# A change to a kernel

A Trainium2 kernel in raw Bass. Each change is traced through the code before it is run; then its result is given, and at the end why.

## The inputs

From the reference program:

~~~python
kernel_name = 'mk_xattn_ffn_d2_seqx_r8_188b6d'
~~~

The reference program's inputs, by name, type and shape:

~~~text
x: float32 [4, 256, 256]
itok_BxS_13_99985: int32 [4, 256]
ctx_2048: float32 [4, 256, 256]
L0_ffn_Wq: float32 [256, 256]
L0_ffn_Wk: float32 [256, 256]
L0_ffn_Wv: float32 [256, 256]
L0_ffn_Wo: float32 [256, 256]
L0_ffn_w_ln1: float32 [256]
L0_ffn_w_ln2: float32 [256]
L0_ffn_Wr: float32 [8, 256]
L0_ffn_Wg: float32 [8, 512, 256]
L0_ffn_Wu: float32 [8, 512, 256]
L0_ffn_Wd: float32 [8, 256, 512]
L1_xattn_w: float32 [256]
L1_xattn_u: float32 [256]
L1_ffn_w1: float32 [1024, 256]
L1_ffn_w2: float32 [256, 1024]
~~~

## The kernel

This version passes the check below. Parts that the changes do not touch are left out, as marked.

~~~python
import concourse.bass as bass
from concourse import mybir
from contextlib import ExitStack
def mixed_block_kernel(nc, x, ids, ctx_t, wqkv_t, wo_t, wr_t, wexp, ln1, ln2, ln2_col, decay, decay_row, bonus, w1_t, w2_t, out):
    F = mybir.dt.float32
    R = mybir.dt.float32r
    BF = mybir.dt.bfloat16
    I32 = mybir.dt.int32
    U32 = mybir.dt.uint32
    ALU = mybir.AluOpType
    ACT = mybir.ActivationFunctionType
    AX = mybir.AxisListType.X
    P = 128
# ... lines 14 to 16 left out
    NT = N // P
    B = 4
    S = N // B
    TB = S // P
    NE_A = ctx_t.shape[1]
    H = 16
    HD = D // H
# ... lines 24 to 35 left out
    with ctx:
        base = ctx.enter_context(ExitStack())
        def sb(scope, name, shape, dt=F):
# ... lines 39 to 115 left out
        xn_b = sb(scope_q, "xn_b", [P, 2, D])
        scope_q.close()
        yc = sb(base, "yc", [P, YB, 2, D])
        hc = sb(base, "hc", [P, 2, D])
# ... lines 120 to 129 left out
        w1_raw = we_hi[:, WE:WE + KC * F1].bitcast(F)
        w2_raw = we_hi[:, WE + KC * F1:WE + KC * F1 + FC * D].bitcast(F)
# ... lines 132 to 150 left out
        v_aug = sb(scope_b, "v_aug", [P, 2, TB, H, 2 * HD])
        junk = sb(scope_b, "junk", [P, 4, 3 * P], BF)
        negmax = sb(scope_b, "negmax", [P, 2, TB, H])
# ... lines 154 to 159 left out
        q_pack = (q_pack0, q_pack2, q_pack1, q_pack0)
        k_pack = (k_pack0, k_pack2, k_pack1, k_pack0)
# ... lines 162 to 204 left out
        bank = [ctx.enter_context(nc.psum_tensor(f"bank{i}", [P, 512], F)) for i in range(8)]
        qk_dram = nc.dram_tensor("qk_dram", (B, 2, 2, P, KC * S), F, kind="Internal").ap()
        xn_dram = nc.dram_tensor("xn_dram", (N, D), F, kind="Internal").ap()
        y_dram = nc.dram_tensor("y_dram", (NSLOT * P, D), F, kind="Internal").ap()
# ... lines 209 to 215 left out
        consts = sem("consts")
# ... lines 217 to 240 left out
        a_u_in = sem("a_u_in")
# ... lines 242 to 245 left out
        a_lo2_in = sem("a_lo2_in")
# ... lines 247 to 250 left out
        a_y_in = sem("a_y_in")
        a_x = sem("a_x")
        b_xn = sem("b_xn")
        b_tr = sem("b_tr")
# ... lines 255 to 259 left out
        pack_in = [sem(f"pack_in{b}") for b in range(B)]
        pack_ones = sem("pack_ones")
        b_v = sem("b_v")
        b_vaug = sem("b_vaug")
        s_done = sem("s_done")
        max_done = sem("max_done")
# ... lines 266 to 312 left out
        c_ev = sem("c_ev")
        c_pq = sem("c_pq")
        c_ytr = sem("c_ytr")
        c_ln = sem("c_ln")
        c_guess = sem("c_guess")
        d_inv_h = sem("d_inv_h")
        d_inv_g = sem("d_inv_g")
        d_deq_h = sem("d_deq_h")
        d_hr = sem("d_hr")
        d_htr = sem("d_htr")
        d_htc = sem("d_htc")
        d_up = sem("d_up")
        d_gelu = sem("d_gelu")
        d_gr = sem("d_gr")
        d_gtr = sem("d_gtr")
        d_gtc = sem("d_gtc")
        d_down = sem("d_down")
        d_out = sem("d_out")
        out_done = [sem(f"out_done{i}") for i in range(2)]
# ... lines 332 to 350 stand in the diff
            b, hp = m // HP, m % HP
            return b - 1 if b >= 1 and hp == at else None
        def quad_at(m):
            g = m // 2 - 1
            return g if m % 2 == 0 and 0 <= g < NP // 2 else None
        KEY_BANK = [4, 5, 7, 3]
        EXP_BANK = [6, 2, 6, 2]
        def values_of(b):
            return ctx_sb[:, :, b * S:(b + 1) * S]
        def wo_turned(m, k):
            return hc[:, m, k * P:(k + 1) * P]
        def keys_of(b):
            return bank[KEY_BANK[b]][:, :].rearrange("p (k t) -> p k t", k=KC)
        @block.sync
        def _(sp):
            xv = x.rearrange("(i p) d -> p i d", p=P)
            sp.dma_start(x_sb[:, 0:2, :], xv[:, 0:2, :]).then_inc(in_x[0], 16)
            sp.dma_start(ctx_sb[:, :, :], ctx_t.rearrange("(k p) e f -> p k (e f)", p=P)).then_inc(in_ctx, 16)
            sp.dma_start(ids_sb[:, :], ids).then_inc(in_small, 16)
            sp.dma_start(x_sb[:, 2:NT, :], xv[:, 2:NT, :]).then_inc(in_x[1], 16)
            for dst, src in ((ln1_sb, ln1), (ln2_row, ln2.to_broadcast([P, D])), (ln2_sb, ln2_col), (decay_sb, decay), (w_row, decay_row), (bonus_sb, bonus)):
                sp.dma_start(dst[:, :], src).then_inc(in_small, 16)
            sp.dma_start(wqkv[:, :, :], wqkv_t.rearrange("(k p) n -> p k n", p=P)).then_inc(in_attn_w, 16)
            sp.dma_start(wo[:, :, :], wo_t.rearrange("(k p) n -> p k n", p=P)).then_inc(in_attn_w, 16)
            sp.dma_start(wr[:, :, :], wr_t.rearrange("(k p) n -> p k n", p=P)).then_inc(in_attn_w, 16)
            sp.dma_start(w1_raw.rearrange("p (k n) -> p k n", k=KC), w1_t.rearrange("k p n -> p k n")).then_inc(in_ffn_w, 16)
            sp.dma_start(w2_raw.rearrange("p (k n) -> p k n", k=FC), w2_t.rearrange("k p n -> p k n")).then_inc(in_ffn_w, 16)
            def load_expert(e):
                r = e % RING
                sp.dma_start(we_lo[:, r * WE:(r + 1) * WE].bitcast(F), wexp[e]).then_inc(in_expert[r], 16)
            for e in range(RING - 1):
                load_expert(e)
            def load_pack(b):
                sp.wait_ge(parts_out[b], 32)
# ... lines 385 to 397 stand in the diff
                    sp.dma_start(qk_dram[b, qk].rearrange("l p (k n) -> p l k n", k=KC),
                                 qk_parts[:, qk, :, :, :].bitcast(F)).then_inc(parts_out[b], 16)
# ... lines 400 to 406 stand in the diff
                sp.dma_start(xn_dram[i * P:(i + 1) * P, :], x2_n[:, i % 2, :]).then_inc(xn_out[i % 2], 16)
            store_parts(0)
            load_pack(0)
            store_parts(1)
            load_pack(1)
            store_parts(2)
            store_max(0)
            load_pack(2)
            store_parts(3)
            store_max(1)
            load_pack(3)
            store_max(2)
            for i in range(TB):
                store_x2(i)
            sp.wait_ge(st_done, 2 * H)
            load_expert(RING - 1)
            store_max(3)
            for i in range(TB, 2 * TB):
                store_x2(i)
            for i in range(2 * TB, NT):
                store_x2(i)
            sp.wait_ge(route_pos, 1)
            for e in range(RING, NE):
                done = sp.value_load(incl_i[0:1, e - RING:e - RING + 1], min_val=0, max_val=NSLOT)
                sp.wait_ge(m_y, done + 1)
                load_expert(e)
            for i in range(NT):
                sp.wait_ge(d_out, i + 1)
                sp.dma_start(out[i * P:(i + 1) * P, :], x_out[:, i % 2, :]).then_inc(out_done[i % 2], 16)
            for u in range(2):
                sp.wait_ge(out_done[u], 16 * (NT // 2))
        @block.gpsimd
        def _(pool):
# ... lines 440 to 451 left out
            g.affine_select(out=ident[:, :], in_=ident[:, :], compare_op=ALU.not_equal, fill=1.0,
                            base=0, pattern=[[-1, P]], channel_multiplier=1).then_inc(consts, 1)
# ... lines 454 to 469 left out
            g.iota(thresh[:, :, :], pattern=[[0, NE], [P, NT]], base=0, channel_multiplier=0,
                   allow_small_or_imprecise_dtypes=True)
            g.iota(iota_s[:, :, :], pattern=[[1, NSE], [0, NE]], base=0, channel_multiplier=0,
                   allow_small_or_imprecise_dtypes=True)
            g.iota(tok_no[:, :], pattern=[[P, NT]], base=0, channel_multiplier=1,
                   allow_small_or_imprecise_dtypes=True)
            link(g.iota(t_row[:, :, :], pattern=[[0, KC], [1, S]], base=0, channel_multiplier=0,
                        allow_small_or_imprecise_dtypes=True))
            g.affine_select(out=t_row[:, :, :], in_=t_row[:, :, :], compare_op=ALU.not_equal, fill=0.0,
                            base=-1, pattern=[[1, KC], [0, S]], channel_multiplier=1)
            g.affine_select(out=ident_b[:, :], in_=ident_b[:, :], compare_op=ALU.not_equal, fill=1.0,
                            base=0, pattern=[[-1, P]], channel_multiplier=1)
            g.affine_select(out=earlier[:, :], in_=earlier[:, :], compare_op=ALU.is_gt, fill=0.0,
                            base=0, pattern=[[1, P]], channel_multiplier=-1)
            for c in (0, 2):
                g.affine_select(out=causal_t[:, c * P:(c + 1) * P], in_=causal_t[:, c * P:(c + 1) * P],
                                compare_op=ALU.is_ge, fill=-BIG, base=0, pattern=[[1, P]], channel_multiplier=-1)
            link(g.affine_select(out=causal[:, P:2 * P], in_=causal[:, P:2 * P], compare_op=ALU.is_ge,
                                 fill=-BIG, base=0, pattern=[[-1, P]], channel_multiplier=1))
# ... lines 489 to 494 stand in the diff
                last = g.tensor_scalar(wqkv[:, k, :], wqkv[:, k, :], ln1_sb[:, k:k + 1], 1.0, ALU.mult, ALU.mult)
            last.then_inc(wqkv_scaled, 1)
            for k in range(KC):
                last = g.tensor_scalar(wr[:, k, :], wr[:, k, :], ln2_sb[:, k:k + 1], 1.0, ALU.mult, ALU.mult)
            last.then_inc(wr_scaled, 1)
            for i in range(NT):
                pool.wait_ge(a_y_in, i + 1)
                link(g.tensor_tensor(x_sb[:, i, :], x_sb[:, i, :], a_y[:, i % 2, 0, :], ALU.add))
                g.tensor_tensor(x_sb[:, i, :], x_sb[:, i, :], a_y[:, i % 2, 1, :], ALU.add).then_inc(a_x, 1)
                pool.wait_ge(stats_in[1], i + 1)
                g.tensor_scalar(rs_tmp[:, 1, i, 0:1], mv[:, 1, i, 1:2], EPS, 1.0, ALU.add, ALU.mult)
                link(g.tensor_scalar(rs_tmp[:, 1, i, 1:2], mv[:, 1, i, 1:2], 1.0 + EPS, EPS * EPS, ALU.mult, ALU.add))
                g.tensor_tensor(rs_b[:, i, :], rs_tmp[:, 1, i, 0:2], neghalf[:, :], ALU.pow).then_inc(rstd_in[1], 1)
# ... lines 508 to 513 stand in the diff
                r = e % RING
                hi = we_hi[:, r * WE:(r + 1) * WE]
                lo = we_lo[:, r * WE:(r + 1) * WE]
                pool.wait_ge(in_expert[r], 16 * (e // RING + 1))
                link(g.tensor_scalar(hi, lo.bitcast(F), 1.0, 0.0, ALU.mult, ALU.add))
                g.tensor_tensor(lo, lo.bitcast(F), hi.bitcast(F), ALU.subtract).then_inc(split_done, 1)
            for m in range(NP + HP):
                bt = ep_batch(m, EP_WO)
                if bt is not None:
                    tiles = slice(bt * TB, (bt + 1) * TB)
                    pool.wait_ge(stats_in[2], TB * (bt + 1))
                    link(g.tensor_scalar(rs_tmp[:, 2, tiles, 1], rs_tmp[:, 2, tiles, 1], EPS, 1.0, ALU.add, ALU.mult))
                    g.tensor_tensor(rs[:, 2, tiles], rs_tmp[:, 2, tiles, 1], neghalf[:, :], ALU.pow).then_inc(rstd_in[2], 1)
            pool.wait_ge(route_tok, 1)
            for u in range(2):
                pool.wait_ge(xn_out[u], 16 * (NT // 2))
            for s in range(NSLOT):
                if s >= GATHERS:
                    pool.wait_ge(xg_in[s % GATHERS], 16 * (s // GATHERS))
                g.indirect_dma_start(xg[:, s, :], None, xn_dram,
# ... lines 534 to 550 left out
            def c_times_v(b):
# ... lines 552 to 554 left out
                if b >= 2:
                    pool.wait_ge(c_ytr, TB * (b - 1))
# ... lines 557 to 589 left out
        def _(act):
# ... lines 591 to 617 left out
            def b_high(m):
# ... lines 619 to 622 left out
                a.activation(qk_parts[:, qk, 0, :, :], bank[7][:, :].rearrange("p (k n) -> p k n", k=KC),
                             ACT.Copy, scale=(HD ** -0.5 if qk == 0 else 1.0)).then_inc(b_hi, 1)
# ... lines 625 to 628 left out
            for i in range(NT):
                act.wait_ge(a_u_in, i + 1)
                a.activation(a_sig[:, i % 2, :], a_u[:, i % 2, :], ACT.Silu).then_inc(a_sig_in, 1)
                if i >= 4:
                    b_high(i - 4)
                act.wait_ge(a_tr2, i + 1)
                if i >= 2:
                    act.wait_ge(a_down, 2 * (i - 1))
                a.activation(a_acthi[:, i % 2, :, :].rearrange("p k n -> p (k n)"), bank[5][:, 0:D],
                             ACT.Copy).then_inc(a_hi2_in, 1)
                if i + 1 < NT:
                    a_share(i + 1)
                if i + 2 < NT:
                    a_first(i + 2)
                a_shares2(i)
                if i >= 2:
                    b_turned(i - 2)
            b_high(4)
            b_high(5)
            def v_copy(b):
                act.wait_ge(b_v, b + 1)
# ... lines 650 to 656 stand in the diff
                act.wait_ge(nm_tr, b + 1)
                if b >= 1:
                    act.wait_ge(nm_in[b - 1], 32)
                a.activation(negmax_t[:, :], bank[EP_Z][0:H, 0:S], ACT.Copy, scale=-1.0).then_inc(nm_row, 1)
            act.wait_ge(wo_tr, 1)
            a.activation(hc[:, :, :].rearrange("p m n -> p (m n)"), bank[4][:, :], ACT.Copy).then_inc(wo_turned_in, 1)
            act.wait_ge(wc_mm, 1)
            a.activation(wc[:, :, :].rearrange("p k e -> p (k e)"), bank[5][:, 0:KC * NE], ACT.Copy).then_inc(wc_in, 1)
            nm_copy(0)
            b_turned(6)
            b_turned(7)
            for m in range(NP + HP):
                b, hp = m // HP, m % HP
                if m < NP:
                    for n in (2 * m, 2 * m + 1):
                        act.wait_ge(st_done, n + 1)
                        if n >= E_RING:
                            act.wait_ge(av_done, n - E_RING + 1)
                        a.activation(E_sb[:, n % E_RING, :], bank[4 + n % 2][:, 0:3 * P], ACT.Exp).then_inc(exp_done, 1)
                if m in NM_AT:
                    nm_copy(NM_AT[m])
                if m in P_AT:
                    b_high(P_AT[m])
                bt = ep_batch(m, EP_HT)
                if bt is not None:
# ... lines 682 to 688 stand in the diff
                gidx = quad_at(m)
                if gidx is not None:
                    act.wait_ge(av_done, 4 * (gidx + 1))
                    if gidx >= 4:
                        act.wait_ge(ep_ot, gidx // 4)
                    a.activation(o_t[:, gidx % 4, :], bank[6][:, 0:S], ACT.Copy).then_inc(o_copied, 1)
            act.wait_ge(gate_d, 1)
            a.activation(gate[:, 1, :], gate[:, 0, :], ACT.Exp).then_inc(gate_e, 1)
            def m_xhigh(s):
                act.wait_ge(m_tr, s + 1)
                if s >= 2:
                    act.wait_ge(m_u, s - 1)
                a.activation(xg_hi[:, s % 2, :, :].rearrange("p k n -> p (k n)"), bank[0][:, 0:D],
                             ACT.Copy).then_inc(m_xhi, 1)
            def m_silu(s):
                act.wait_ge(m_g, s + 1)
                a.activation(sil[:, s % 2, :], bank[1 + s % 2][:, :], ACT.Silu).then_inc(m_sil, 1)
            def m_ahigh(s):
                act.wait_ge(m_at, s + 1)
                a.activation(act_hi[:, s % 2, :, :].rearrange("p k n -> p (k n)"), bank[5][:, :],
# ... lines 709 to 732 left out
            def c_exp(b):
                act.wait_ge(c_tr, TB * (b + 1))
                if b >= 2:
                    act.wait_ge(c_ytr, TB * (b - 1))
# ... lines 737 to 791 left out
        def _(dve):
# ... lines 793 to 798 left out
            def stats(kind, i, src):
                link(v.bn_stats(stat6[:, i % 2, :], src))
                v.bn_aggr(mv[:, kind, i, :], stat6[:, i % 2, :]).then_inc(stats_in[kind], 1)
            def normalise(dst, kind, i, src, factor=None):
                return v.tensor_scalar(dst, src, mv[:, kind, i, 0:1],
# ... lines 804 to 816 left out
            for k in range(KC):
                dve.wait_ge(ctx_hi_in, k + 1)
                v.tensor_tensor(ctx_lo[:, k, :], ctx_sb[:, k, :], ctx_hi[:, k, :].bitcast(F), ALU.subtract)\
# ... lines 820 to 834 left out
            def a_low(i):
                dve.wait_ge(a_hi_in, i + 1)
                v.tensor_tensor(a_lo[:, i % 2, :, :].rearrange("p k n -> p (k n)"), bank[4][:, 0:D],
                                a_hi[:, i % 2, :, :].rearrange("p k n -> p (k n)").bitcast(F), ALU.subtract)\
                    .then_inc(a_lo_in, 1)
            def a_select(i):
# ... lines 841 to 848 left out
                last.then_inc(a_u_in, 1)
# ... lines 850 to 855 left out
            def a_low2(i):
                dve.wait_ge(a_hi2_in, i + 1)
                v.tensor_tensor(a_actlo[:, i % 2, :, :].rearrange("p k n -> p (k n)"), bank[5][:, 0:D],
                                a_acthi[:, i % 2, :, :].rearrange("p k n -> p (k n)").bitcast(F), ALU.subtract)\
                    .then_inc(a_lo2_in, 1)
            def a_others(i):
# ... lines 862 to 867 left out
                last.then_inc(a_y_in, 1)
# ... lines 869 to 877 left out
            def b_low(m):
                qk = m % 2
                dve.wait_ge(b_hi, m + 1)
                v.scalar_tensor_tensor(qk_parts[:, qk, 1, :, :], bank[7][:, :].rearrange("p (k n) -> p k n", k=KC),
                                       HD ** -0.5 if qk == 0 else 1.0, qk_parts[:, qk, 0, :, :].bitcast(F),
                                       ALU.mult, ALU.subtract).then_inc(b_lo, 1)
            def quantise(step):
                j = step // 3
                raw, dst = ((w1_raw, w1q), (w2_raw, w2q))[j]
                if step % 3 == 0:
                    link(v.tensor_scalar(raw, raw, wscale[:, j:j + 1], MAGIC, ALU.mult, ALU.add))
                elif step % 3 == 1:
                    link(v.tensor_scalar(raw, raw, MAGIC + 1.0, MAGIC - 1.0, ALU.min, ALU.max))
                else:
                    last = v.tensor_scalar(dst[:, :, :].rearrange("p k n -> p (k n)"), raw, MAGIC, None, ALU.subtract)
                    if j == 1:
                        last.then_inc(w_quant, 1)
            def row_max(m):
                b, h = where(m)
                dve.wait_ge(s_done, m + 1)
                if h == 0 and b >= 2:
                    dve.wait_ge(nm_tr, b - 1)
                for t in range(TB):
                    keys = (t + 1) * P
                    last = v.tensor_tensor_reduce(
                        out=junk[:, m % 4, t * P:t * P + keys], in0=row_banks(m // 2)[h % 2][:, t * P:t * P + keys],
# ... lines 904 to 909 stand in the diff
                stats(0, i, x_sb[:, i, :])
            a_select(0)
            for i in range(4, NT):
                stats(0, i, x_sb[:, i, :])
            for i in range(NT):
                a_gate(i)
                if i + 2 < NT:
# ... lines 917 to 922 stand in the diff
                if i >= 4:
                    b_low(i - 4)
                if i + 1 < NT:
                    a_select(i + 1)
                if i + 2 < NT:
                    a_low(i + 2)
                if i >= 1:
                    b_stats(i - 1)
                if i == 1:
                    dve.wait_ge(in_ffn_w, 32)
                    v.tensor_reduce(wabs[:, 0:1], w1_raw, AX, ALU.add, apply_absolute_value=True)
                    v.tensor_reduce(wabs[:, 1:2], w2_raw, AX, ALU.add, apply_absolute_value=True).then_inc(w_abs_in, 1)
                if i == 2:
                    dve.wait_ge(w_tot, 1)
                    link(v.tensor_scalar(wmean[:, :], bank[7][:, 0:2], 1.0 / (F1 * D), EPS, ALU.mult, ALU.max))
                    v.reciprocal(wscale[:, :], wmean[:, :]).then_inc(w_scale_in, 1)
                if 0 <= i - QUANT_AT < 3:
                    if i == QUANT_AT:
# ... lines 941 to 964 stand in the diff
                tiles = slice(bt * TB, (bt + 1) * TB)
                v.tensor_tensor(logit[:, tiles, :], bank[EP_Z][:, 0:TB * NE].rearrange("p (t e) -> p t e", t=TB),
                                ratio[:, 1, tiles].unsqueeze(2).to_broadcast([P, TB, NE]), ALU.mult).then_inc(ep_bsc, 1)
            def ep_norm(bt):
                dve.wait_ge(ep_ot, bt + 1)
                for t, src in enumerate((bank[EP_X], bank[EP_Y])):
                    o = src[:, :].rearrange("p (h c) -> p h c", h=H)
                    last = v.reciprocal(rden[:, t, :], o[:, :, HD])
                link(last)
                for t, src in enumerate((bank[EP_X], bank[EP_Y])):
                    o = src[:, :].rearrange("p (h c) -> p h c", h=H)
                    v.tensor_tensor(h_tok[:, t, :].rearrange("p (h d) -> p h d", h=H), o[:, :, 0:HD],
                                    rden[:, t, :].unsqueeze(2).to_broadcast([P, H, HD]), ALU.mult).then_inc(ep_h, 1)
            def ep_add(bt):
                dve.wait_ge(ep_wo, TB * (bt + 1))
                tiles = range(bt * TB, (bt + 1) * TB)
                both = res[:, bt * TB:(bt + 1) * TB, :].rearrange("p t d -> p (t d)")
                link(v.tensor_tensor(both, bank[EP_X][:, :], both, ALU.add))
                for i in tiles:
# ... lines 984 to 991 left out
            def ep_rms(bt):
                dve.wait_ge(rstd_in[2], bt + 1)
                for i in range(bt * TB, (bt + 1) * TB):
# ... lines 995 to 998 left out
            def ep_top(bt):
                dve.wait_ge(ep_lg, bt + 1)
                tiles = range(bt * TB, (bt + 1) * TB)
                both = logit[:, bt * TB:(bt + 1) * TB, :].rearrange("p t e -> p (t e)")
                link(v.tensor_tensor(both, bank[EP_Y][:, 0:TB * NE], both, ALU.add))
                for i in tiles:
                    last = v.max(top8[:, i, :], logit[:, i, :])
                link(last)
                for i in tiles:
                    last = v.max_index(top8i[:, i, :], top8[:, i, :], logit[:, i, :])
                last.then_inc(ep_lgc, 1)
            def split_piece(e, j):
                if j == 0:
                    dve.wait_ge(in_expert[e], 16)
                piece = slice(e * WE + j * WE // W_PIECES, e * WE + (j + 1) * WE // W_PIECES)
                link(v.tensor_copy(we_hi[:, piece], we_lo[:, piece].bitcast(F)))
                low = v.tensor_tensor(we_lo[:, piece], we_lo[:, piece].bitcast(F), we_hi[:, piece].bitcast(F),
                                      ALU.subtract)
                if j == W_PIECES - 1:
                    low.then_inc(split_done, 1)
            for m in range(NP + HP):
                for at, piece in ((EP_BASE, ep_scale), (EP_OT, ep_norm), (EP_WO, ep_top), (EP_WO, ep_add),
                                  (EP_RMS, ep_rms)):
                    bt = ep_batch(m, at)
                    if bt is not None and (bt < B - 1 or at < EP_WO or piece is ep_top):
# ... lines 1024 to 1031 stand in the diff
                for e, at in enumerate(SPLIT_AT):
                    if 0 <= m - at < W_PIECES:
                        split_piece(e, m - at)
            dve.wait_ge(ep_lgc, B)
            for c in range(2):
                last = v.tensor_copy(sel_f[:, c, :], top8i[:, :, c])
            link(last)
            for c in range(2):
                last = v.tensor_tensor(onehot[:, c, :, :], iota_e[:, :, :],
                                       sel_f[:, c, :].unsqueeze(2).to_broadcast([P, NT, NE]), ALU.is_equal)
            link(last)
            v.tensor_tensor(picked[:, 0:NT, :], onehot[:, 0, :, :], onehot[:, 1, :, :], ALU.add).then_inc(picked_in, 1)
            dve.wait_ge(ranks, 1)
            counts = bank[1][:, NT * NE:(NT + 1) * NE]
            link(v.tensor_tensor(cmp_e[:, :, :], thresh[:, :, :], counts.unsqueeze(2).to_broadcast([P, NE, NT]),
                                 ALU.is_lt))
            link(v.tensor_reduce(nslot[:, :], cmp_e[:, :, :], AX, ALU.add))
            link(v.tensor_tensor_scan(incl[:, :], nslot[:, :], zero8[:, :], 0.0, ALU.add, ALU.add))
            link(v.tensor_tensor(rowbase[:, :], incl[:, :], nslot[:, :], ALU.subtract))
            link(v.scalar_tensor_tensor(rank[:, :, :], rowbase[:, :].unsqueeze(1).to_broadcast([P, NT, NE]), float(P),
# ... lines 1052 to 1088 left out
            def m_xlow(s):
                dve.wait_ge(m_xhi, s + 1)
                v.tensor_tensor(xg_lo[:, s % 2, :, :].rearrange("p k n -> p (k n)"), bank[0][:, 0:D],
                                xg_hi[:, s % 2, :, :].rearrange("p k n -> p (k n)").bitcast(F), ALU.subtract)\
                    .then_inc(m_xlo, 1)
            def m_alow(s):
                dve.wait_ge(m_ahi, s + 1)
                v.tensor_tensor(act_lo[:, s % 2, :, :].rearrange("p k n -> p (k n)"), bank[5][:, :],
                                act_hi[:, s % 2, :, :].rearrange("p k n -> p (k n)").bitcast(F), ALU.subtract)\
# ... lines 1098 to 1200 left out
        def _(pe):
            t_ = nc.tensor
            def mm3(dst, l_hi, l_lo, r_hi, r_lo, start, stop):
                t_.matmul(dst, l_hi, r_hi, start=start, stop=False)
                t_.matmul(dst, l_hi, r_lo, start=False, stop=False)
                return t_.matmul(dst, l_lo, r_hi, start=False, stop=stop)
            def transpose_d(dst, src, chunks=KC, idt=None):
                for k in range(chunks):
                    last = t_.transpose(dst[:, k * P:(k + 1) * P], src[:, k * P:(k + 1) * P],
# ... lines 1210 to 1217 left out
            def a_first(i):
                pe.wait_ge(a_h_in, i + 1)
                if i == 0:
                    pe.wait_ge(consts, 1)
# ... lines 1222 to 1224 left out
            def a_upper(i, c):
# ... lines 1226 to 1228 left out
                if i >= 1:
                    pe.wait_ge(a_u_in, i)
# ... lines 1231 to 1236 left out
            def a_lower(i, c):
                pe.wait_ge(a_lo2_in, i + 1)
                if i >= 1:
                    pe.wait_ge(a_y01 if c == 0 else a_y_in, i)
                a_product(i, c, a_acthi, a_actlo, bank[2 + c][:, :]).then_inc(a_down, 1)
            def b_turn(i):
                pe.wait_ge(b_xn, i + 1)
                if i >= 1:
                    pe.wait_ge(b_ht, i)
                transpose_d(bank[6], xn_b[:, i % 2, :]).then_inc(b_tr, 1)
            def b_product(n):
                b, qk = n // 2, n % 2
                if n == 0:
                    pe.wait_ge(wqkv_scaled, 1)
                    pe.wait_ge(w_scale_in, 1)
                else:
                    pe.wait_ge(b_lo, n)
                pe.wait_ge(b_ht, TB * (b + 1))
                for m in range(KC):
                    for k in range(KC):
                        last = t_.matmul(bank[7][:, m * S:(m + 1) * S],
# ... lines 1258 to 1263 stand in the diff
                a_upper(0, c)
            for i in range(NT):
                if i + 1 < NT:
                    a_upper(i + 1, 0)
# ... lines 1268 to 1286 stand in the diff
                        last = t_.matmul(bank[EP_X][:, t * D:(t + 1) * D], h_t[:, k, b * S + t * P:b * S + (t + 1) * P],
                                         wqkv[:, k, 2 * D:3 * D], start=(k == 0), stop=(k == KC - 1))
                last.then_inc(b_v, 1)
            def max_rows(b):
                pe.wait_ge(max_done, H * (b + 1))
                if b == 0:
                    pe.wait_ge(b_lo, 6)
                elif b == 1:
                    pe.wait_ge(b_lo, 2 * B)
                else:
                    pe.wait_ge(ep_htc, b - 1)
# ... lines 1298 to 1322 stand in the diff
                    pe.wait_ge(nm_in[b], 32)
                if r >= 1:
                    pe.wait_ge(exp_done, 2 * r)
# ... lines 1326 to 1332 stand in the diff
                    t_.matmul(bank[4 + odd][:, 0:S], k[parts[odd], j, 0:P], q[parts[odd], j, :], start=False, stop=False)
                for odd in range(2):
                    t_.matmul(bank[4 + odd][:, S:S + P], k[parts[odd], j, P:S], q[parts[odd], j, P:S],
                              start=False, stop=True).then_inc(st_done, 1)
            def weighted_values(g):
                b = 4 * g // H
                pe.wait_ge(exp_done, 4 * g + 4)
                if g % 4 == 0:
                    pe.wait_ge(b_vaug, b + 1)
                if g >= 1:
                    pe.wait_ge(o_copied, g)
                dst = bank[6]
                for half in range(TB):
                    for n in range(4 * g, 4 * g + 4):
                        h = n % H
                        r = slice(32 * (n % 4), 32 * (n % 4) + 32)
                        E = E_sb[:, n % E_RING, :]
                        if half == 0:
                            t_.matmul(dst[r, 0:S], v_aug[:, b % 2, 0, h, :], E[:, 0:S], start=True, stop=False)
                        else:
                            t_.matmul(dst[r, P:S], v_aug[:, b % 2, 1, h, :], E[:, S:S + P], start=False, stop=True)\
                                .then_inc(av_done, 1)
            def ep_turn_o(bt):
                pe.wait_ge(o_copied, 4 * (bt + 1))
                pe.wait_ge(b_vaug, min(bt + 2, B))
                if bt >= 1:
                    pe.wait_ge(stats_in[2], TB * bt)
                    pe.wait_ge(ep_lgc, bt)
                for t in range(TB):
                    for gr in range(H // 4):
                        last = t_.transpose(bank[(EP_X, EP_Y)[t]][:, gr * P:(gr + 1) * P], o_t[:, gr, t * P:(t + 1) * P],
                                            ident[:, :])
                last.then_inc(ep_ot, 1)
            def ep_turn_h(bt):
                pe.wait_ge(ep_h, TB * (bt + 1))
                pe.wait_ge(ep_bsc, bt + 1)
                for t in range(TB):
                    last = transpose_d(bank[EP_Z][:, t * D:(t + 1) * D], h_tok[:, t, :])
                last.then_inc(ep_ht, 1)
            def ep_base(bt):
# ... lines 1373 to 1375 left out
                for t in range(TB):
                    for k in range(KC):
                        last = t_.matmul(bank[EP_Z][:, t * NE:(t + 1) * NE],
# ... lines 1379 to 1381 left out
            def ep_logits(bt):
                pe.wait_ge(ep_htc, bt + 1)
                for t in range(TB):
                    for k in range(KC):
                        last = t_.matmul(bank[EP_Y][:, t * NE:(t + 1) * NE], ho_t[:, t, k, :], wc[:, k, :],
                                         start=(k == 0), stop=(k == KC - 1))
                last.then_inc(ep_lg, 1)
            def ep_out(bt, t):
                for k in range(KC):
                    last = t_.matmul(bank[EP_X][:, t * D:(t + 1) * D], ho_t[:, t, k, :], wo[:, k, :],
                                     start=(k == 0), stop=(k == KC - 1))
                last.then_inc(ep_wo, 1)
            def turn_wo():
                pe.wait_ge(a_lo_in, NT)
                for m in range(KC):
                    for k in range(KC):
                        last = t_.transpose(bank[4][:, (m * KC + k) * P:(m * KC + k + 1) * P],
                                            wo[:, k, m * P:(m + 1) * P], ident[:, :])
                last.then_inc(wo_tr, 1)
            def join_weights():
                pe.wait_ge(wr_scaled, 1)
                pe.wait_ge(wo_turned_in, 1)
                pe.wait_ge(a_lo2_in, NT)
                for k in range(KC):
                    for m in range(KC):
# ... lines 1407 to 1426 stand in the diff
                    score_col_pair(m)
                if m in NM_AT:
                    max_rows(NM_AT[m])
                if m in P_AT:
                    b_product(P_AT[m])
                for at, piece in ((EP_BASE, ep_base), (EP_OT, ep_turn_o), (EP_HT, ep_turn_h), (EP_WO, ep_logits)):
                    bt = ep_batch(m, at)
                    if bt is not None:
                        piece(bt)
                bt = ep_batch(m, EP_WO)
                if bt is not None:
# ... lines 1438 to 1444 stand in the diff
                    pe.wait_ge(b_vaug, b + 1)
# ... lines 1446 to 1453 stand in the diff
            pe.wait_ge(picked_in, 1)
            flat = picked[:, :, :].rearrange("p i e -> p (i e)")
            t_.matmul(bank[1][:, 0:(NT + 1) * NE], earlier[:, :], flat, start=True, stop=False)
            for i in range(NT):
                reps = NT - i
                last = t_.matmul(bank[1][:, (i + 1) * NE:(NT + 1) * NE].rearrange("p (i e) -> p i e", i=reps),
                                 ones_b[:, :], picked[:, i:i + 1, :].to_broadcast([P, reps, NE]),
                                 start=False, stop=(i == NT - 1))
            last.then_inc(ranks, 1)
            ep_out(B - 1, 1)
            for n in range(2 * NT):
                c, i = n // NT, n % NT
                if i == 0:
                    pe.wait_ge(route_oh, c + 1)
                last = t_.matmul(bank[2][:, 0:NSE], slot_oh[:, c, i, :], slot_val[:, c, i, :],
                                 start=(n == 0), stop=(n == 2 * NT - 1))
            last.then_inc(route_mm, 1)
            def m_transpose(s):
                pe.wait_ge(xg_in[s % GATHERS], 16 * (s // GATHERS + 1))
                if s >= 1:
# ... lines 1474 to 1529 left out
            def c_keys(i):
                b, tt = i // TB, i % TB
                dst = keys_of(b)
                if tt == 0:
                    t_.matmul(dst, w_row[:, :], t_row[:, :, :], start=True, stop=False)
                pe.wait_ge(c_h, i + 1)
                for k in range(KC):
                    last = t_.matmul(dst[:, k, tt * P:(tt + 1) * P], hc[:, i % 2, k * P:(k + 1) * P], ident[:, :],
                                     start=False, stop=(tt == TB - 1 and k == KC - 1))
                last.then_inc(c_tr, 1)
            def c_result(i):
                b, tt = i // TB, i % TB
# ... lines 1542 to 1546 left out
                cols = slice(tt * P, (tt + 1) * P)
                for j, (st, now) in enumerate(((q_st, e_now), (p_st, e_v))):
                    for k in range(KC):
                        dst = bank[i % 2][:, (1 - j) * D + k * P:(1 - j) * D + (k + 1) * P]
                        t_.matmul(dst, st[:, b, k, cols], ident[:, :], start=True, stop=False)
                        last = t_.matmul(dst, now[:, b % 2, k, cols], ident[:, :], start=False, stop=True)
# ... lines 1553 to 1558 left out
            def d_up_products(i):
                pe.wait_ge(d_htc, i + 1)
                for c in range(2):
                    if i >= 1:
                        pe.wait_ge(d_gelu, 2 * (i - 1) + c + 1)
                    for k in range(KC):
                        last = t_.matmul(bank[2 + c][:, :], q_ht[:, i % 2, k, :], w1q[:, k, c * 512:(c + 1) * 512],
# ... lines 1566 to 1574 left out
            def d_down_products(i):
# ... lines 1576 to 1578 left out
                elif i == 1:
                    pe.wait_ge(stats_in[4], NT - 1)
                for j in range(FC):
                    last = t_.matmul(bank[7 - i % 2 * 7][:, 0:D], q_gt[:, i % 2, j, :], w2q[:, j, :],
# ... lines 1583 to 1607 left out
def kernel(**inputs):
# ... lines 1609 to 1613 left out
    P, D = 128, 256
# ... lines 1615 to 1623 left out
    odd, dim = np.divmod(odd_dim, hd)
    spread = (2 * (jj * (D // P) + chunk) + odd) * hd + dim
# ... lines 1626 to 1654 left out
~~~

## The check

Each version is built for the chip and then run in the instruction-level simulator with its race detector on. The run must end, and the outputs must be finite and agree with the reference within bounds. A version can fail by a data race, a semaphore race, a deadlock, NaN or inf, wrong values, a read of memory that it has not written, or a refusal by the build. The simulator fills memory that was never written with NaN and refuses most reads of bytes that still belong to an earlier tile.

## Change 1, to the kernel above

~~~diff
--- before.py
+++ after.py
@@ -332,19 +332,23 @@
         block = ctx.enter_context(nc.Block())
         NP = B * H // 2
         HP = H // 2
+        MAX_ROW = 4 * HD - 1
         LEAD = 12
+        FRONT = 10
         NM_AT = {(b + 1) * HP - LEAD + 1: b for b in range(1, B)}
         P_AT = {1: 6, 3: 7}
         QUANT_AT = 2
         W_PIECES = 4
         SPLIT_AT = [2 * HP + 2, 2 * HP + 6, 3 * HP + 2]
         EP_BASE, EP_OT, EP_HT, EP_WO, EP_RMS = 0, 1, 2, 3, 4
-        V_AT = 4
+        V_AT = 5
         EP_X, EP_Y, EP_Z = 0, 1, 7
+        def rows_at(m):
+            return range(FRONT if m == 0 else m + LEAD, min(m + LEAD + 1, NP))
         def row_banks(r):
-            return bank[0:2] if r < LEAD and r % 2 == 0 else bank[2:4]
+            return bank[0:2] if r < LEAD and (r % 2 == 0 or r == 1) else bank[2:4]
         def row_bank_free(r):
-            return 2 * (r - 1) if r < LEAD else 2 * r
+            return 2 * (r - 1) if 3 < r < LEAD else 2 * r
         def where(n):
             return n // H, n % H
         def ep_batch(m, at):
@@ -385,13 +389,13 @@
                 if b == 3:
                     sp.wait_ge(st_done, H)
                 else:
-                    sp.wait_ge(pack_ones, b + 1)
+                    sp.wait_ge(pack_ones, 2 * (b + 1))
                 for qk, pack, order in ((0, q_pack, (0, 1, 0)), (1, k_pack, (0, 0, 1))):
                     for odd in range(2):
                         for c, part in enumerate(order):
-                            r0 = 64 * odd + HD * c
+                            rows = slice(64 * odd + c, 64 * odd + 4 * HD, 4)
                             src = qk_dram[b, qk, part].rearrange("(o d c) (k n) -> o d (c k) n", o=2, d=HD, k=KC)[odd]
-                            sp.dma_start(pack[b][r0:r0 + HD, :, :].bitcast(F), src).then_inc(pack_in[b], 16)
+                            sp.dma_start(pack[b][rows, :, :].bitcast(F), src).then_inc(pack_in[b], 16)
             def store_parts(b):
                 for qk in range(2):
                     sp.wait_ge(b_lo, 2 * b + qk + 1)
@@ -400,7 +404,7 @@
             def store_max(b):
                 sp.wait_ge(nm_row, b + 1)
                 for odd in range(2):
-                    r0 = 64 * odd + 3 * HD
+                    r0 = 64 * odd + MAX_ROW
                     sp.dma_start(q_pack[b][r0:r0 + 1, :, :].bitcast(F), negmax_t[odd:H:2, :].bitcast(F)).then_inc(nm_in[b], 16)
             def store_x2(i):
                 sp.wait_ge(ep_xn, i + 1)
@@ -489,6 +493,7 @@
             pool.sem_inc(consts, 1)
             for b in range(2):
                 g.memset(k_pack[b][:, :, :].bitcast(F), 1.0).then_inc(pack_ones, 1)
+                g.memset(q_pack[b][:, :, :].bitcast(F), 0.0).then_inc(pack_ones, 1)
             pool.wait_ge(in_attn_w, 48)
             pool.wait_ge(in_small, 112)
             for k in range(KC):
@@ -508,6 +513,7 @@
             pool.wait_ge(a_down, 2 * NT)
             pool.wait_ge(stats_in[1], NT)
             g.memset(k_pack[2][:, :, :].bitcast(F), 1.0).then_inc(pack_ones, 1)
+            g.memset(q_pack[2][:, :, :].bitcast(F), 0.0).then_inc(pack_ones, 1)
             for i in range(2):
                 g.memset(v_aug[:, i, :, :, :], 1.0).then_inc(pack_ones, 1)
             def split_expert(e):
@@ -650,7 +656,7 @@
                 if b >= 2:
                     act.wait_ge(av_done, H * (b - 1))
                 if b < 2:
-                    act.wait_ge(pack_ones, 5)
+                    act.wait_ge(pack_ones, 8)
                 a.activation(v_aug[:, b % 2, :, :, 0:HD],
                              bank[EP_X][:, :].rearrange("p (t h d) -> p t h d", t=TB, h=H), ACT.Copy).then_inc(b_vaug, 1)
             def nm_copy(b):
@@ -682,7 +688,7 @@
                     act.wait_ge(ep_ht, bt + 1)
                     a.activation(ho_t[:, :, :, :].rearrange("p t k n -> p (t k n)"), bank[EP_Z][:, :], ACT.Copy)\
                         .then_inc(ep_htc, 1)
-                if m == 0:
+                if m == 1:
                     v_copy(0)
                 if hp == V_AT and b + 1 < B:
                     v_copy(b + 1)
@@ -904,6 +910,9 @@
                         in1=causal[:, 2 * P - keys:2 * P], scale=1.0, scalar=-3e38, op0=ALU.add, op1=ALU.max,
                         accum_out=negmax[:, b % 2, t, h:h + 1])
                 last.then_inc(max_done, 1)
+            def row_pair(r):
+                for n in (2 * r, 2 * r + 1):
+                    row_max(n)
             a_low(0)
             a_low(1)
             for i in range(2, 4):
@@ -917,6 +926,9 @@
                     a_norm(i + 2)
                 if i >= 1:
                     a_others(i - 1)
+                if i == NT - 1:
+                    dve.wait_ge(consts, 2)
+                    row_pair(0)
                 a_low2(i)
                 if i >= 2:
                     b_norm(i - 2)
@@ -941,24 +953,20 @@
                         dve.wait_ge(w_scale_in, 1)
                     for step in range(2 * (i - QUANT_AT), 2 * (i - QUANT_AT) + 2):
                         quantise(step)
-            def row_pair(r):
-                for n in (2 * r, 2 * r + 1):
-                    row_max(n)
+            row_pair(1)
             a_others(7)
-            dve.wait_ge(consts, 2)
-            row_pair(0)
+            row_pair(2)
+            row_pair(3)
             b_low(4)
-            row_pair(1)
             b_stats(7)
-            for r in range(2, 6):
+            for r in range(4, 7):
                 row_pair(r)
             b_low(5)
-            for r in range(6, 8):
-                row_pair(r)
+            row_pair(7)
             b_norm(6)
             row_pair(8)
             b_norm(7)
-            for r in range(9, LEAD):
+            for r in range(9, FRONT):
                 row_pair(r)
             def ep_scale(bt):
                 dve.wait_ge(ep_bs, bt + 1)
@@ -1024,8 +1032,8 @@
                         piece(bt)
                 if m in P_AT:
                     b_low(P_AT[m])
-                if m + LEAD < NP:
-                    row_pair(m + LEAD)
+                for r in rows_at(m):
+                    row_pair(r)
                 if m == 0:
                     link(v.reciprocal(ratio[:, 0, :], rs_b[:, :, 1]))
                     link(v.tensor_tensor(ratio[:, 1, :], ratio[:, 0, :], rs_b[:, :, 0], ALU.mult))
@@ -1258,6 +1266,27 @@
                                          wqkv[:, k, qk * D + m * P:qk * D + (m + 1) * P],
                                          h_t[:, k, b * S:(b + 1) * S], start=(k == 0), stop=(k == KC - 1))
                 last.then_inc(b_qk, 1)
+            def heads_of(r):
+                b, j = r // HP, r % HP
+                return b, j, [slice(64 * odd, 64 * odd + MAX_ROW) for odd in range(2)]
+            def score_row_pair(r):
+                b, j, parts = heads_of(r)
+                if j == 0:
+                    pe.wait_ge(pack_in[b], 192)
+                if r == 0:
+                    pe.wait_ge(a_u_in, NT)
+                elif r == 3:
+                    pe.wait_ge(a_y_in, NT)
+                else:
+                    pe.wait_ge(max_done, row_bank_free(r))
+                q, k = q_pack[b], k_pack[b]
+                for t in range(TB):
+                    for odd in range(2):
+                        last = t_.matmul(row_banks(r)[odd][:, t * P:t * P + (t + 1) * P],
+                                         q[parts[odd], j, t * P:(t + 1) * P], k[parts[odd], j, 0:(t + 1) * P],
+                                         start=True, stop=True)
+                        if t == TB - 1:
+                            last.then_inc(s_done, 1)
             a_first(0)
             a_first(1)
             for c in range(2):
@@ -1268,19 +1297,24 @@
                 a_middle(i)
                 if i + 1 < NT:
                     a_upper(i + 1, 1)
+                if i == NT - 1:
+                    score_row_pair(0)
                 a_lower(i, 0)
                 if i + 2 < NT:
                     a_first(i + 2)
                 if i >= 2:
                     b_turn(i - 2)
+                if i == NT - 1:
+                    score_row_pair(1)
                 a_lower(i, 1)
+                if i == NT - 1:
+                    score_row_pair(2)
                 if i == 2:
                     pe.wait_ge(w_abs_in, 1)
                     pe.wait_ge(consts, 2)
                     t_.matmul(bank[7][:, 0:2], ones_f[:, :], wabs[:, :], start=True, stop=True).then_inc(w_tot, 1)
                 if i >= 3:
                     b_product(i - 3)
-            pe.wait_ge(a_u_in, NT)
             def v_proj(b):
                 for t in range(TB):
                     for k in range(KC):
@@ -1298,25 +1332,6 @@
                 for t in range(TB):
                     last = t_.transpose(bank[EP_Z][0:H, t * P:(t + 1) * P], negmax[:, b % 2, t, :], ident[:, :])
                 last.then_inc(nm_tr, 1)
-            def heads_of(r):
-                b, j = r // HP, r % HP
-                return b, j, [slice(64 * odd, 64 * odd + 3 * HD) for odd in range(2)]
-            def score_row_pair(r):
-                b, j, parts = heads_of(r)
-                if j == 0:
-                    pe.wait_ge(pack_in[b], 192)
-                if r == 1:
-                    pe.wait_ge(a_y_in, NT)
-                elif r >= 2:
-                    pe.wait_ge(max_done, row_bank_free(r))
-                q, k = q_pack[b], k_pack[b]
-                for t in range(TB):
-                    for odd in range(2):
-                        last = t_.matmul(row_banks(r)[odd][:, t * P:t * P + (t + 1) * P],
-                                         q[parts[odd], j, t * P:(t + 1) * P], k[parts[odd], j, 0:(t + 1) * P],
-                                         start=True, stop=True)
-                        if t == TB - 1:
-                            last.then_inc(s_done, 1)
             def score_col_pair(r):
                 b, j, _ = heads_of(r)
                 if j == 0:
@@ -1326,7 +1341,7 @@
                 else:
                     pe.wait_ge(wc_in, 1)
                 q, k = q_pack[b], k_pack[b]
-                parts = [slice(64 * odd, 64 * odd + 3 * HD + 1) for odd in range(2)]
+                parts = [slice(64 * odd, 64 * odd + MAX_ROW + 1) for odd in range(2)]
                 for odd in range(2):
                     t_.matmul(bank[4 + odd][:, 0:3 * P], ident_b[:, :], causal_t[:, :], start=True, stop=False)
                 for odd in range(2):
@@ -1407,20 +1422,19 @@
                         last = t_.matmul(bank[5][:, k * NE:(k + 1) * NE], wo_turned(m, k), wr[:, m, :],
                                          start=(m == 0), stop=(m == KC - 1))
                 last.then_inc(wc_mm, 1)
-            score_row_pair(0)
-            score_row_pair(1)
+            for r in range(3, 6):
+                score_row_pair(r)
             b_product(5)
             turn_wo()
-            for r in range(2, 9):
+            for r in range(6, 9):
                 score_row_pair(r)
-                if r == 4:
+                if r == 6:
                     join_weights()
             max_rows(0)
-            score_row_pair(9)
             b_turn(6)
-            score_row_pair(10)
+            for r in range(9, FRONT):
+                score_row_pair(r)
             b_turn(7)
-            score_row_pair(11)
             for m in range(NP + HP):
                 b, hp = m // HP, m % HP
                 if m < NP:
@@ -1438,7 +1452,7 @@
                     ep_out(bt, 0)
                     if bt < B - 1:
                         ep_out(bt, 1)
-                if m == 0:
+                if m == 1:
                     pe.wait_ge(max_done, 2 * (LEAD - 1))
                     v_proj(0)
                 if hp == V_AT and b + 1 < B:
@@ -1446,8 +1460,8 @@
                     if b >= 1:
                         pe.wait_ge(stats_in[2], TB * b)
                     v_proj(b + 1)
-                if m + LEAD < NP:
-                    score_row_pair(m + LEAD)
+                for r in rows_at(m):
+                    score_row_pair(r)
                 gidx = quad_at(m)
                 if gidx is not None:
                     weighted_values(gidx)
~~~

### Trace

**Step 1. Hunks in order.**
- Constants: `MAX_ROW` = 63, `FRONT` = 10, `V_AT` 4→5, new `rows_at`. Row pair 1 moves to `bank[0:2]`, and `row_bank_free` changes for r ≤ 3.
- `load_pack`: waits `pack_ones` 2(b+1) and writes pack rows with partition step 4.
- `store_max`: row 64·odd+63.
- Pool: three new `q_pack` memsets to 0.0. `pack_ones` grows.
- Act: `v_copy` waits 8; `v_copy(0)` goes to m=1.
- Vector: `row_pair(0)` goes inside i=7, the rest is reordered, and pairs 10 to 12 go to m=0.
- PE: score functions move up, pairs 0 to 2 are issued inside i=7, `v_proj(0)` goes to m=1. Column scores contract 64 rows.

**Step 2. Pack layout.** H=16, HD=16, KC=2, S=256. `slice(64 * odd + c, 64 * odd + 4 * HD, 4)` gives 16 rows, 4d+c for c=0,1,2. The source is `o d (c k) n` at `[odd]`: [16, 8, 256]. The destination is [16, 8, 256]. The count is 2·2·3·16 = 192, matching `pack_in`. The partition step of 4 is in dim 0 of a DMA; the Trainium skill's DMA page takes the partition from dim 0 and bars only later dims from stepping partitions. The legal-shape question closes there.

**Step 3. Do rows 4d+3 carry garbage?** Row scores contract rows 0..62: the gap rows 3, 7, ..., 59 hold q = 0.0 and k = 1.0, so they add zero. Column scores contract 0..63: row 63 is q = −max, k = 1. Batch 3 reuses pack0: gap rows stay zero, and row 63 holds batch 0's maximum, which the 63-row slice excludes. `store_max(3)` overwrites it after `sp.wait_ge(st_done, 2 * H)`, and the column product waits `nm_in[b], 32`. The values are right.

**Step 4. Memset against DMA.** Pool increments: k0, q0, k(b=1), q(b=1), k(b=2), q(b=2), two `v_aug`, total 8. Load 0 needs 2, load 1 needs 4, load 2 needs 6, `v_copy` needs 8. Each threshold falls after the proper memset. `store_max(b)` follows `load_pack(b)` on the SP queue, whose waits already cover the memset of row 63. Load 3 waits `st_done` 16, the last column pair of batch 0. One engine's memsets supply all increments, so no wait can be met by a different set.

**Step 5. PSUM ownership of banks 0 to 3.**
- r=0: banks 0,1 after `a_u_in` 8.
- r=1: banks 0,1 after max_done 2.
- r=2: banks 0,1 after 4.
- r=3: banks 2,3 after `a_y_in` 8.
- r=4: banks 0,1 after 6, so pair 2 is done.
- r=5: banks 2,3 after 8, so pair 3 is done.
- r=11: 20, so pair 9 is done.
- r=12: banks 2,3 after 24, so pair 11 is done.

`v_proj(0)` writes bank 0 after max_done 22, meaning pair 10, the last user of banks 0,1. Every bank's previous reader is covered.

**Step 6. Can PE and Vector lock at i=7?** PE score 0 needs `pack_in[0]`, hence `b_lo` 2, which `b_low(1)` gives at i=5, and `a_u_in` 8, from `a_select(7)` at i=6. Vector reaches `row_pair(0)` after `a_gate(7)` and `a_others(6)`; the latter's products are PE's `a_lower(6, 1)` in the previous trip. Then Vector runs `a_low2(7)`, `b_norm(5)`, `b_low(3)`, `b_stats(6)`. `b_low(3)` needs `b_product(3)`, issued at PE i=6. PE meanwhile runs `a_lower(7,0)`, `b_turn(5)`, score 1 (max_done 2), `a_lower(7,1)`, then score 2, which needs max_done 4 from `row_pair(1)`, the first item after Vector's loop. That needs s_done 4 only, already issued. No cycle.

**Step 7. Between the loops.** `a_others(7)` needs `a_down` 16, issued before score 2. PE's `b_product(4)` needs `b_lo` 4, done. Score 3 needs `a_y_in` 8; scores 4 and 5 need max_done 6 and 8, from pairs 2 and 3. Vector's `b_low(4)` needs `b_product(4)`, before score 3 on PE. `b_product(5)` needs `b_lo` 5. Score 6 needs 10, score 7 needs 12, score 8 needs 14 plus `pack_in[1]`, fed by `b_lo` 4. `join_weights` waits for Act, which has only `b_high(4)`, `b_high(5)` and the turned-wo copy ahead; `b_product(5)` and `turn_wo()` precede it. `max_rows(0)` needs max_done 16 and `b_lo` 6: both come before `b_norm(6)`. Score 9 needs 16. `b_turn(7)` follows `b_norm(7)`. It flows.

**Step 8. Main loop.** `rows_at(0)` = 10,11,12; `rows_at(1)` = 13; `rows_at(19)` = 31; `rows_at(20)` is empty. Pairs 0..9 precede the loop, so all 32 appear once on both engines. At m=0 PE needs `nm_in[0]` and `wc_in`, neither depending on pair 10. `v_proj(0)` and `v_copy(0)` both move to m=1; on PE it follows `b_product(6)`, on Act `b_high(6)`: the same order. `weighted_values(0)` at m=2 needs `b_vaug` 1, given at m=1.

**Step 9. `V_AT` = 5.** `v_proj(1)` is at m=5, needed by `ep_turn_o(0)` at m=9 (`b_vaug` 2) and quad 4 at m=10. `v_proj(2)` at m=13 waits `stats_in[2]` 2, from `ep_add(0)` at m=12, so bank 0 has been read. It is needed at m=17. `v_copy(2)` waits `av_done` 16, quad 3 at m=8. `v_proj(3)` at m=21 needs batch 1's stats from m=20. `max_rows` at the same m precedes `v_proj` on PE, as `nm_copy` precedes `v_copy` on Act.

**Step 10. SBUF scopes.** Does `row_pair(0)`, now before `a_low2(7)`, write `junk` or `negmax` over live stage-A bytes? Both are in `scope_b`, next to `v_aug`, whose memset waits `a_down` 16, which hints at reuse of stage-A space for `v_aug`. The offsets and the stage-A allocations are left out, so nothing printed shows an overlap with `junk`. The early `q_pack[0]` and `q_pack[1]` memsets face the same gap; their `k_pack` twins are cleared at the same spot. This remains open, not a finding.

**Step 11. Neighbours and names.** `heads_of` and `score_row_pair` are defined before the PE loop that calls them; `row_pair` before the Vector loop. `dve.wait_ge(consts, 2)` precedes the first read of `causal`. Removing the stand-alone PE wait on `a_u_in` leaves that wait inside r=0, earlier in the same queue.

**Step 12. Forecast.** No printed line yields a lock, a bank conflict or a wrong value. The riskiest new access is score pair 1 in banks 0,1, closed by `pe.wait_ge(max_done, row_bank_free(r))` with 2. The remaining doubt is a race through unseen placement of `junk`, `negmax` or the q packs. A pass is expected.

Verdict before the run: it passes the check (chance of passing: 74 in 100).

### Result

The version passed the check. It also gave the right result on a Trainium2 chip.

## Why change 1 passed

A near version failed with a data race:

~~~text
RaceCondition: Single-core race (core 0)
WRITE(xn_b) without proper synchronization with prior op READ(hc) which is PE instruction #298, but this WRITE is only synchronized with PE instructions through #297.
Prior Instruction I-3270 :  PE Matmult wait:S[a_lo2_in]>=8 out=[dt.float32@bank5_set:[[512, 128], [1, 8]]] in=[dt.float32@wr_set:[[16, 128], [1, 8]], dt.float32@hc_set:[[512, 128], [1, 128]]] start_tensor_calc=True stop_tensor_calc=False tile_size=(128, 128) tile_position=(0, 0) 
[cut]
~~~

From that version to this one:

~~~diff
--- before.py
+++ after.py
@@ -1429,5 +1429,5 @@
             for r in range(6, 9):
                 score_row_pair(r)
-                if r == 7:
+                if r == 6:
                     join_weights()
             max_rows(0)
~~~

The tightest place is memory shared by two names. `xn_b` is taken in `scope_q`; after `scope_q.close()`, `hc` is allocated, and the near version's message shows an `xn_b` write meeting an `hc` read. `join_weights` reads `hc` through `wo_turned(m, k)`; Vector's `b_norm(6)` writes `xn_b` again (its body is left out).

What orders them is a score wait. Vector runs `row_pair(7)` just before `b_norm(6)`, and its second `row_max` waits `s_done` 16, raised by PE's score pair 7. With `if r == 6:`, the join matmuls precede pair 7 on PE. The Trainium skill's TensorE page states that MATMULs start and complete in program order, so that wait covers every `hc` read.

With `if r == 7:`, pair 7 came first and the join after it. The wait then reached PE only "through #297", while the `hc` read is #298, a Matmult waiting `a_lo2_in` 8, as `join_weights` does. The message names that read and an `xn_b` write; that the write is `b_norm(6)` is likely.

The kernel before the change joined at `r == 4`, ahead of pair 7 as well. The deciding rule comes from the code plus that page; the message confirms it.

The trace in hindsight. The pass was reached without the riskiest point: step 7 takes `join_weights` only as a lock question, and step 1 omits its move to `r == 6`. Steps 5 to 8, on bank owners and cycles, carried the forecast.

Step 9 is false twice: "from `ep_add(0)` at m=12" should be m=11, and "batch 1's stats from m=20" should be m=19, since `EP_WO` is 3; both still precede `v_proj(2)` at m=13 and `v_proj(3)` at m=21.

Step 10 rested on left-out offsets; the run settles its doubt over `junk`, `negmax` and the packs for the checker. It missed the printed `xn_b`/`hc` reuse.

To carry over. When a change moves a block of compute on one engine, find which later writer reuses the memory that the block reads, and check that the writer's existing waits cover the last of those reads, as a wait raised by that read or by a compute instruction that the same engine issues after it does.
